# A change to a kernel

A Trainium2 kernel in raw Bass. Each change is traced through the code before it is run; then its result is given, and at the end why.

## The inputs

The reference program's inputs, by name, type and shape:

~~~text
x: float32 [4, 512, 256]
ctx_1024: float32 [4, 512, 256]
mask_Bx1xSxS2_ik1: int32 [4, 1, 512, 512]
L0_xattn_adj: float32 [512, 512]
L0_xattn_Wq: float32 [256, 256]
L0_xattn_bq: float32 [256]
L0_xattn_Wk: float32 [256, 256]
L0_xattn_bk: float32 [256]
L0_xattn_Wv: float32 [256, 256]
L0_xattn_bv: float32 [256]
L0_xattn_Wo: float32 [256, 256]
L0_xattn_bo: float32 [256]
L0_ffn_gate_w: float32 [16, 256]
L0_ffn_Wg: float32 [16, 1024, 256]
L0_ffn_Wu: float32 [16, 1024, 256]
L0_ffn_Wd: float32 [16, 256, 1024]
L0_ffn_Sg: float32 [512, 256]
L0_ffn_Su: float32 [512, 256]
L0_ffn_Sd: float32 [256, 512]
~~~

## The kernel

This version passes the check below. Parts that the changes do not touch are left out, as marked.

~~~python
from contextlib import ExitStack
import concourse.bass as bass
from concourse import mybir
ALU = mybir.AluOpType
ACT = mybir.ActivationFunctionType
F32 = mybir.dt.float32
F32R = mybir.dt.float32r
BF16 = mybir.dt.bfloat16
I32 = mybir.dt.int32
U32 = mybir.dt.uint32
AX = mybir.AxisListType
P = 128
EPS = 1e-5
MASKED = 1e30
LARGEST = 3e38
Q_PART = [0, 0, 0, 1, 1, 2]
K_PART = [0, 1, 2, 0, 1, 0]
PAIR_RUNS = [(0, 3), (3, 5), (5, 6)]
STORES = (len(Q_PART), 3)
BATCH_STEPS = 64
QK_RING = 3
SP_RING = 13
PT_RING = 22
LAG = 7
PV_AT, PV_EVERY = 5, 4
BY_VECTOR = (1, 3, 6, 8, 12, 14)
WARM = {"start": 15}
BY_TENSOR = 2
START = [(-15, "xT", 0, "act", 4), (-15, "xT", 1, "act", 5), (-13, "k", 0, "act", 3), (-11, "q", 0, "act", 6),
         (-10, "sk", 0, "act", 3), (-9, "sk", 1, "act", 4), (-8, "q", 1, "dve", 0), (-7, "sq", 0, "act", 5),
         (-6, "sq", 1, "act", 6)]
START_LATER = [(4, "k", 1, "dve"), (6, "v", 0, "dve"), (8, "v", 1, "dve"), (11, "v", 2, "dve"), (14, "v", 3, "dve")]
PROJECTIONS = [6, 8, 12, 15, 39, 42, 55, 57, 60, 63]
FIRST_PROJECTIONS = [17, 19, 22, 26]
DIVISION = 4
OUTPUTS = [22, 24, 26, 28, 31, 33, 45, 47, 49]
LAST_OUTPUTS = [21, 22, 23, 24, 25, 26, 31, 32, 34]
class Job:
    def __init__(self, step, kind, b, i, engine, edge, bank=None):
        self.first = step - (kind in "qk" and not edge)
        self.step, self.kind, self.b, self.i, self.engine = step, kind, b, i, engine
        self.edge, self.bank = edge, bank
def plan_jobs(B):
    jobs = []
    for b in range(B):
        at = BATCH_STEPS * (b - 1)
        if b == 0:
            jobs += [Job(step, kind, 0, i, engine, True, bank) for step, kind, i, engine, bank in START]
            jobs += [Job(step, kind, 0, i, engine, False) for step, kind, i, engine in START_LATER]
        else:
            steps = (FIRST_PROJECTIONS if b == 1 else PROJECTIONS[:4]) + PROJECTIONS[4:]
            kinds = [("xT", 0, "act"), ("xT", 1, "act"), ("q", 0, "dve"), ("k", 0, "dve"), ("q", 1, "dve"),
                     ("k", 1, "dve"), ("v", 0, "dve"), ("v", 1, "dve"), ("v", 2, "dve"), ("v", 3, "dve")]
            for step, (kind, i, engine) in zip(steps, kinds):
                jobs.append(Job(at + step, kind, b, i, engine, False))
        last = b == B - 1
        for g in range(4):
            jobs.append(Job(BATCH_STEPS * b + 16 * (g + 2) + DIVISION, "norm", b, g, "dve", last and g == 3))
        at = BATCH_STEPS * (b + 1)
        steps = LAST_OUTPUTS if last else OUTPUTS
        kinds = [("aT", 0, "act"), ("aT", 1, "act"), ("y", 0, "dve"), ("y", 1, "dve"), ("y", 2, "dve"),
                 ("y", 3, "dve"), ("xn2T", 0, "act"), ("xn2T", 1, "act"), ("lg", 0, "dve")]
        for step, (kind, i, engine) in zip(steps, kinds):
            jobs.append(Job(at + step, kind, b, i, engine, last))
    jobs.sort(key=lambda j: j.step)
    norms = [j for j in jobs if j.kind == "norm"]
    for j, before in zip(norms, [None] + norms):
        j.before_norm = before and (before.kind, before.b, before.i)
    done, held, edges = {"act": 0, "dve": 0}, {}, 0
    for n, j in enumerate(jobs):
        j.n = n
        done[j.engine] += 1
        j.done = done[j.engine]
        if j.bank is None:
            j.bank = 1 + edges % 2 if j.edge else 0
            edges += j.edge
        j.before = held.get(j.bank)
        held[j.bank] = j
    return jobs
def build(nc, x, ctxT, mask, adj, WqT, bq, WkT, bk, WvT, bv, WoT, bo, gateT, WgT, WuT, WdT,
          SgT, SuT, SdT, out):
    T, D = x.shape
    B = mask.shape[0]
    S = T // B
    H = 16
    DH = D // H
    E = gateT.shape[1]
    I = WgT.shape[2]
    IS = SgT.shape[1]
    C = 2 * T // E
    NT = T // P
    QT = S // P
    DC = D // P
    UNITS = B * H * QT
    FIRST = -16
    LAST = UNITS + 37
    x_v = x.rearrange("(n p) d -> p n d", p=P)
    out_v = out.rearrange("(n p) d -> p n d", p=P)
    jobs = plan_jobs(B)
    job = {(j.kind, j.b, j.i): j for j in jobs}
    norms = [(-16, 1, 0, 2, False), (10, 1, 1, 2, True)]
    norms += [(BATCH_STEPS * (b - 1) - 8, 1, b, 4, True) for b in range(2, B)]
    norms += [(BATCH_STEPS * (b + 1) + 36, 2, b, 4, True) for b in range(B - 1)]
    norms += [(BATCH_STEPS * B + 29, 2, B - 1, 2, True)]
    norms.sort()
    norm_n = {(which, b): n for n, (_, which, b, _, _) in enumerate(norms)}
    with ExitStack() as ctx:
        def sb(name, shape, dt, stack=ctx, side=None):
            return stack.enter_context(nc.sbuf_tensor(name, shape, dt, side=side))
        def sem(name):
            return ctx.enter_context(nc.semaphore(name))
        q_d = nc.dram_tensor("q_stacks", [B, H, len(Q_PART), DH, S], BF16, kind="Internal").ap()
        k_d = nc.dram_tensor("k_parts", [B, H, 3, DH, S], BF16, kind="Internal").ap()
        xn2_d = nc.dram_tensor("xn2_rows", [T, D], F32, kind="Internal").ap()
        ps_s = [ctx.enter_context(nc.psum_tensor(f"ps_s{i}", [P, 512], F32)) for i in range(3)]
        ps_t = [ctx.enter_context(nc.psum_tensor(f"ps_t{i}", [P, 512], F32)) for i in range(3)]
        ps_u = ctx.enter_context(nc.psum_tensor("ps_u", [P, 512], F32))
        ps_m = ctx.enter_context(nc.psum_tensor("ps_m", [P, 512], F32))
        ident = sb("ident", [P, P], F32)
        logits = sb("logits", [P, NT, E], F32)
        x1 = sb("x1", [P, NT, D], F32)
        same_e = sb("same_e", [P, P], F32)
        earlier = sb("earlier", [P, P], F32)
        slot_row = sb("slot_row", [P, C], BF16)
        att = ExitStack()
        late = ExitStack()
        ctx.enter_context(late)
        ctx.enter_context(att)
        xn2T = sb("xn2T", [P, DC, T], F32, late, "right")
        proj = ExitStack()
# ... lines 131 to 139 left out
        us = sb("us", [P, S], F32, proj, "right")
        rc = sb("rc", [P, QT, 4], F32, proj, "right")
        o_sb = sb("o_sb", [P, QT, D], F32, proj, "right")
        attnT = sb("attnT", [P, DC, S], F32, proj, "right")
        am0 = sb("am0", [P, QT, S], F32, att)
        va0 = sb("va0", [P, QT, H, 32], F32, att)
        wq, wk, wv = [sb(f"w_{n}", [P, DC, D], F32, att) for n in "qkv"]
        ctx_sb = sb("ctx_sb", [P, DC, S], F32, att)
        xlnT = sb("xlnT", [P, DC, S], F32, att)
        q32 = [sb(f"q32_{i}", [P, S], F32, att) for i in range(2)]
        parts = [sb(f"parts{i}", [P, 3, S], BF16, att) for i in range(2)]
        mk = [sb(f"mk{i}", [P, S], F32, att) for i in range(2)]
        bq_scaled = sb("bq_scaled", [P, DC], F32, att)
        bv_b = sb("bv_b", [P, D], F32, att)
        bqk = sb("bqk", [P, 2, DC], F32, att)
        am = [am0, sb("am1", [P, QT, S], F32, att)]
        qs = [sb(f"qs{i}", [96, 4, S], BF16, att) for i in range(QK_RING)]
        ks = [sb(f"ks{i}", [96, 4, S], BF16, att) for i in range(QK_RING)]
        va = [va0, sb("va1", [P, QT, H, 32], F32, att)]
        sp = [sb(f"sp{i}", [P, S], F32, att) for i in range(SP_RING)]
        mn = sb("mn", [P, SP_RING], F32, att)
        pt = [sb(f"pt{i}", [P, S], F32, att) for i in range(PT_RING)]
        att.close()
        NSEG = NT // 2
        IC = I // P
        PIECES = 4
        PIECE = DC * I // 2
        with ExitStack() as shr:
            sw_raw = [sb(f"sw_raw{j}", [P, DC * IS], F32, shr) for j in range(3)]
        with ExitStack() as shr:
            sw_lo = [sb(f"sw_lo{j}", [P, DC * IS], F32R, shr) for j in range(2)]
            sb("sw_down_place", [P, DC * IS], F32, shr)
            sw_hi = [sb(f"sw_hi{j}", [P, DC * IS], F32R, shr) for j in range(2)]
            sx_hi = [sb(f"sx_hi{i}", [P, DC, S], F32R, shr) for i in range(2)]
            probs = sb("probs", [P, 2, NSEG, E], F32, shr)
            soft = sb("soft", [P, NT, E], F32, shr)
            soft1 = sb("soft1", [P, 3, NT], F32, shr)
            sgl = [sb(f"sgl{i}", [P, S], F32, shr) for i in range(2)]
            shid = [sb(f"shid{i}", [P, IS // P, S], F32, shr) for i in range(2)]
            ptok = sb("ptok", [P, 2 * P], F32, shr)
            zeros = sb("zeros", [P, 2 * P], F32, shr)
            above = sb("above", [P, 2 * P], F32, shr)
            tied = sb("tied", [P, 2 * P], F32, shr)
            prefix = sb("prefix", [P, 2 * P], F32, shr)
            chosen = sb("chosen", [P, 2 * P], F32, shr)
        w_hi = [None, [sb(f"w_hi1_{j}", [P, PIECE], F32R) for j in range(PIECES)]]
        w_lo = [None, [sb(f"w_lo1_{j}", [P, PIECE], F32R) for j in range(PIECES)]]
        d_hi = [[sb(f"d_hi{i}_{j}", [P, PIECE], F32R) for j in range(2)] for i in range(2)]
        d_lo = [[sb(f"d_lo{i}_{j}", [P, PIECE], F32R) for j in range(2)] for i in range(2)]
# ... lines 189 to 221 left out
        for b in range(B):
            for i in range(4):
                slots.append(("up", b, i))
                if b and i in (1, 2):
                    slots.append(("dn", b - 1, 2 * (i - 1)))
        slots += [("dn", B - 1, 0), ("dn", B - 1, 2)]
        ROUNDS = 15
        SHARED_WEIGHTS = [UNITS - 10, UNITS + 2]
        SHARED_X = [UNITS - 4, UNITS + 6]
        EARLY = 2
        def passes_of(q):
            return 3 if slots[q // 4][0] == "up" else 4
        FILLED = [(UNITS + 18, "summed"), (UNITS + 20, "divided"), (UNITS + 22, "turned_out"), (UNITS + 29, "outputs"),
                  (UNITS + 32, "normed"), (UNITS + 36, "logits")]
        points = [("summed", 3), ("divided", 3), ("turned_out", 3), ("outputs", 15), ("normed", 3), ("logits", 9)]
        points += [(n, 9) for n in range(ROUNDS)] + [("ties", 9), ("order", 6), ("turned", 24)]
# ... lines 238 to 278 left out
        s_scat = sem("scattered")
        ps_i, ps_c, ps_d, ps_x = ps_s[0], ps_s[1], ps_s[2], ps_m
        ps_g = [ps_t[0], ps_t[1], ps_t[2], ps_u]
        ps_dn = [ps_d, ps_c]
        def ps_x_of(e):
            return ps_c if isinstance(e, int) and e == 0 else ps_x
        def out_half(e, ch):
            if e == E - 1:
                return (ps_dn[e % 2], ps_t[0])[ch][:, D * ch:D * ch + D], E + ch
            return ps_dn[e % 2][:, D * ch:D * ch + D], e + 1
        def low_part(eng, e, k, j):
            eng.wait_ge(s_whi, PIECES * e + j + 1)
            eng.tensor_tensor(w_lo[k][j][:, :], raw[j][:, :], w_hi[k][j][:, :].bitcast(F32), ALU.subtract).then_inc(s_wlo, 1)
        def bank_up(m):
            return ps_g[m % len(ps_g)]
        def ps_g_of(k, i):
            return ps_g[(IC * k + i) % len(ps_g)]
        def experts(eng, body):
            for e in range(4):
                body(e, e % 2, e // 2, False)
            with eng.Fori(2, E // 2 - 1) as p:
                for k in range(2):
                    body(2 * p + k, k, p, False)
            for k in range(2):
                body(E - 2 + k, k, E // 2 - 1, True)
# ... lines 304 to 316 left out
        s_cin = sem("ctx_in")
# ... lines 318 to 340 left out
        s_parts0 = sem("first_low_parts_ready")
        s_parts = sem("parts_ready")
        s_stored = [sem(f"parts_stored{i}") for i in range(2)]
        s_qkin = [sem(f"qk_in{i}") for i in range(QK_RING)]
        s_score = sem("score_ready")
        s_added = sem("masked_scores_ready")
        s_exp = sem("exp_ready")
        s_tr = sem("transposes_ready")
        s_eva = sem("pt_by_act")
        s_evd = sem("pt_by_dve")
        s_pv = sem("pv_ready")
        s_us = sem("us_ready")
        s_m = sem("job_filled")
        s_done = {"act": sem("job_emptied_by_act"), "dve": sem("job_emptied_by_dve")}
        s_xst = sem("xn2_stored")
        s_out = sem("out_stored")
        def by_act(s):
            return s % 16 not in BY_VECTOR
        act_before = [0]
        for s in range(LAG, UNITS + LAG):
            act_before.append(act_before[-1] + by_act(s))
        def products_of(n):
            return 4 * (n // 16) + n % 4 + 1
        def wait_moved(eng, s):
            n = s - LAG + 1
            if act_before[n]:
                eng.wait_ge(s_eva, act_before[n])
            if n - act_before[n]:
                eng.wait_ge(s_evd, n - act_before[n])
        def wait_job(eng, *key):
            j = job[key]
            eng.wait_ge(s_done[j.engine], j.done)
        def parts_made(eng, n):
            eng.wait_ge(*((s_parts0, 4 - 2 * n) if n < 2 else (s_parts, n - 1)))
        def mask_place(b, qt):
            n = QT * b + qt
            if 2 <= n < QT:
                return sp[SP_RING - 1 - n % 2], s_mask0[n - 2], 16
            n -= 2 * (b > 0)
            return mk[n % 2], s_mask[n % 2], 16 * (n // 2 + 1)
        selectors = [t[:, :].bitcast(BF16)[:, 0:3 * BY_TENSOR * 6 * DH].rearrange("p (k h c d) -> p k h c d", k=3, h=BY_TENSOR, d=DH)
                     for t in (sp[SP_RING - 4], sp[SP_RING - 3])]
        def bank(j):
            return (ps_m, ps_s[0], ps_s[1], ps_t[0], ps_t[1], ps_t[2], ps_u)[j.bank]
        block = ctx.enter_context(nc.Block())
        @block.sync
        def _(sp):
            def load_x(b):
                sp.dma_start(x1[:, QT * b:QT * b + QT, :], x_v[:, QT * b:QT * b + QT, :]).then_inc(s_x[b], 16)
            def load_ctx(b):
                if b:
                    wait_job(sp, "v", b - 1, 3)
                sp.dma_start(ctx_sb[:, :, :], ctxT.rearrange("(c p) t -> p c t", p=P)[:, :, S * b:S * b + S]).then_inc(s_cin, 16)
            def load_adj(b):
                if b >= 2:
                    sp.wait_ge(s_added, BATCH_STEPS * (b - 1))
                sp.dma_start(am[b % 2][:, :, :], adj.rearrange("(n p) k -> p n k", p=P)).then_inc(s_adj, 16)
            def load_first_adj(i):
                lo, hi = ((0, 1), (1, 2), (2, QT))[i]
                sp.dma_start(am[0][:, lo:hi, :], adj.rearrange("(n p) k -> p n k", p=P)[:, lo:hi, :]).then_inc(s_adj0[i], 16)
            def load_mask(b, qt):
                if b:
                    sp.wait_ge(s_am, QT * b + qt - 3)
                to, signal, _ = mask_place(b, qt)
                sp.dma_start(to[:, :].bitcast(I32), mask[b, P * qt:P * qt + P, :]).then_inc(signal, 16)
            def store_parts(b, k):
                n = 4 * b + k
                c, which = k // 2, k % 2
                parts_made(sp, n)
                HP = P // DH
                dst, kinds = (k_d, range(3)) if which else (q_d, Q_PART)
                for i, kind in enumerate(kinds):
                    sp.dma_start(dst[b, HP * c:HP * c + HP, i], parts[n % 2][:, kind, :]).then_inc(s_stored[n % 2], 16)
            def load_qk(G):
                b, g = G // 4, G % 4
                for i in range(2):
                    sp.wait_ge(s_stored[i], 16 * STORES[i] * (2 * b + g // 2 + 1))
                if G >= QK_RING:
                    sp.wait_ge(s_score, 16 * (G - QK_RING + 1))
                lo_h = 0 if G else BY_TENSOR
                sp.dma_start(qs[G % QK_RING][:, lo_h:4, :], q_d[b, 4 * g + lo_h:4 * g + 4].rearrange("h k d t -> (k d) h t")).then_inc(s_qkin[G % QK_RING], 16)
                for lo, hi in PAIR_RUNS:
                    src = k_d[b, 4 * g + lo_h:4 * g + 4, 0:hi - lo].rearrange("h k d t -> (k d) h t")
                    sp.dma_start(ks[G % QK_RING][DH * lo:DH * hi, lo_h:4, :], src).then_inc(s_qkin[G % QK_RING], 16)
# ... lines 425 to 439 left out
            load_x(1)
            for s in range(FIRST, LAST):
                if s == UNITS - 44:
                    sp.wait_ge(s_added, BATCH_STEPS * (B - 1))
                    sp.wait_ge(s_pv, 16 * (B - 1))
                    for t, src in zip(sw_raw, (SgT, SuT, SdT)):
                        src = src.rearrange("(c p) f -> p c f", p=P)
# ... lines 447 to 461 left out
                b, r = s // BATCH_STEPS + 1, s % BATCH_STEPS
                store_at = (17, 21, 44, 48) if b > 1 else (28, 32, 44, 48)
                if 0 < b < B:
                    if r == 1 and b > 1:
# ... lines 466 to 476 left out
                b = s // BATCH_STEPS - 1
                if b >= 0 and s % BATCH_STEPS == (31 if b == B - 1 else 44):
                    sp.wait_ge(s_xn, norm_n[2, b])
                    sp.dma_start(xn2_d.rearrange("(n p) d -> p n d", p=P)[:, QT * b:QT * b + QT, :], xn[:, :, :]).then_inc(s_xst, 16)
            def load(e, j):
                src = (WgT, WuT)[j % 2][e].rearrange("(c p) i -> p c i", p=P)[:, :, I // 2 * (j // 2):I // 2 * (j // 2) + I // 2]
                sp.dma_start(raw[j][:, :].rearrange("p (c i) -> p c i", c=DC), src).then_inc(s_raw[j], 16)
            def load_down(e, j):
                src = WdT[e].rearrange("(c p) d -> p c d", p=P)[:, IC // 2 * j:IC // 2 * j + IC // 2, :]
                if e:
                    sp.wait_ge(s_dlo, 2 * (e - 1) + j + 1)
                sp.dma_start(wd[j][:, :].rearrange("p (c d) -> p c d", d=D), src).then_inc(s_wd[j], 16)
# ... lines 489 to 507 left out
        def _(pool):
            chain = [0]
            def link(ins):
                chain[0] += 1
                ins.then_inc(s_pool, 1)
                pool.wait_ge(s_pool, chain[0])
# ... lines 514 to 528 left out
            for i in range(2):
                link(pool.memset(va[i][:, :, :, DH:32], 0.0))
                pool.memset(va[i][:, :, :, DH:DH + 1], 1.0).then_inc(s_setup, 1)
            pool.wait_ge(s_setup, 4)
            def rstd(n):
                pool.wait_ge(s_stat, n + 1)
                link(pool.tensor_scalar(rs[:, 1, :], mv[:, :, 1], EPS, None, ALU.add))
                pool.tensor_tensor(rs[:, 0, :], rs[:, 1, :], half[:, :], ALU.pow).then_inc(s_rstd, 1)
            def split(b, k):
                n = 4 * b + k
                wait_job(pool, "qk"[k % 2], b, k // 2)
                if n >= 2:
                    pool.wait_ge(s_stored[n % 2], 16 * STORES[n % 2] * (n // 2))
                if n in (2, 3):
                    wait_job(pool, ("sq", "sk")[n % 2], 0, BY_TENSOR - 1)
                q, p = q32[n % 2], parts[n % 2]
                link(pool.tensor_copy(p[:, 0, :], q[:, :]))
                link(pool.tensor_tensor(q[:, :], q[:, :], p[:, 0, :], ALU.subtract))
                link(pool.tensor_copy(p[:, 1, :], q[:, :]))
                pool.tensor_tensor(p[:, 2, :], q[:, :], p[:, 1, :], ALU.subtract).then_inc(s_parts, 1)
            def build_am(b, qt):
                m, signal, count = mask_place(b, qt)
                pool.wait_ge(signal, count)
                if b == 0:
                    pool.wait_ge(s_adj0[qt], 16)
                elif qt == 0:
                    pool.wait_ge(s_adj, 16 * b)
                a = am[b % 2][:, qt, :]
                link(pool.tensor_scalar(m[:, :], m[:, :].bitcast(I32), 0.0, MASKED, ALU.is_equal, ALU.mult))
                pool.tensor_tensor(a, m[:, :], a, ALU.subtract).then_inc(s_am, 1)
            def add_bias(b):
                if b == 0:
                    pool.wait_ge(s_ws, 16 * 3)
                pool.wait_ge(*((s_xn, norm_n[1, b]) if b else (s_xn0, QT)))
                for t in range(QT * b, QT * b + QT):
                    i = pool.tensor_tensor(x1[:, t, :], x1[:, t, :], bo_b[:, :], ALU.add)
                i.then_inc(s_xb, 1)
            def shared_x_low(b):
                pool.wait_ge(s_sxhi, b + 1)
                wait_job(pool, "lg", b, 0)
                x = xn2T[:, :, S * b:S * b + S]
                pool.tensor_tensor(sx_lo[:, :, S * b:S * b + S], x, sx_hi[b % 2][:, :, :].bitcast(F32), ALU.subtract).then_inc(s_sxlo, 1)
            lowered = [0]
            def low_slot():
                kind, b, i = slots[lowered[0]]
                lowered[0] += 1
                if kind == "up":
                    if i == 1 and b and b + 1 < B:
                        shared_x_low(b + 1)
            for s in range(FIRST, LAST):
                for n, (at, which, b, _, _) in enumerate(norms):
                    if at == s:
                        rstd(n)
                if s == UNITS + 25:
                    pool.wait_ge(s_us, 4 * B)
                    link(pool.iota(tok_int[:, :, :, :], [[P, 2], [2 * P, NSEG], [0, E]], base=0, channel_multiplier=0))
# ... lines 585 to 594 left out
                b, r = s // BATCH_STEPS + 1, s % BATCH_STEPS
                split_at = (12, 15, 38, 42) if b > 1 else (23, 27, 38, 42)
                if s == BATCH_STEPS * (B - 1) + 8:
                    for c in range(0, C, P):
# ... lines 599 to 622 left out
            def gather(e):
                pool.wait_ge(s_idx, e + 1)
                pool.wait_ge(s_xst, 16 * B)
                if e >= 2:
                    pool.wait_ge(s_xgt, e - 1)
                for ch in range(2):
                    pool.indirect_dma_start(out=xg[e % 2][:, ch, :], out_offset=None, in_=xn2_d,
                                            in_offset=bass.IndirectOffsetOnAxis(ap=idx[:, e, ch:ch + 1], axis=0)).then_inc(s_gath[e % 2], 16)
            def scatter(e):
                if e:
                    pool.wait_ge(s_scat, 32 * e)
                pool.wait_ge(s_out, 16 * B)
                for ch in range(2):
                    pool.wait_ge(s_eo, 2 * e + ch + 1)
                    pool.indirect_dma_start(out=out, out_offset=bass.IndirectOffsetOnAxis(ap=idx[:, e, ch:ch + 1], axis=0),
                                            in_=eo[e % 2][:, ch, :], in_offset=None,
                                            compute_op=ALU.add).then_inc(s_scat, 16)
            gather(0)
            gather(1)
            for e in range(E):
                if e >= 2:
                    scatter(e - 2)
                if e + 2 < E:
                    gather(e + 2)
            for e in range(E - 2, E):
                scatter(e)
            pool.wait_ge(s_scat, 32 * E)
        @block.scalar
        def _(act):
            def exp(u):
                act.wait_ge(s_added, u + 1)
                act.activation(sp[u % SP_RING][:, :], sp[u % SP_RING][:, :], ACT.Exp, bias=mn[:, u % SP_RING:u % SP_RING + 1], scale=-1.0).then_inc(s_exp, 1)
            def move_pt(s):
                act.wait_ge(s_tr, s - LAG + 1)
                n = s - LAG
                if n >= PT_RING:
                    act.wait_ge(s_pv, products_of(n - PT_RING))
                act.activation(pt[n % PT_RING][:, :], ps_t[s % 3][:, :], ACT.Copy).then_inc(s_eva, 1)
            def empty(j):
                act.wait_ge(s_m, j.n + 1)
                m = bank(j)
                if j.kind == "xT":
                    if j.b:
                        wait_job(act, "k", j.b - 1, 1)
                    i = act.activation(xlnT[:, j.i, :], m[:, :], ACT.Copy)
                if j.kind in ("sk", "sq"):
                    i = act.activation((qs, ks)[j.kind == "sk"][0][:, j.i, :], m[0:6 * DH, :], ACT.Copy)
                if j.kind == "aT":
                    if j.b:
                        wait_job(act, "lg", j.b - 1, 0)
                    i = act.activation(attnT[:, j.i, :], m[:, :], ACT.Copy)
                if j.kind == "xn2T":
                    i = act.activation(xn2T[:, j.i, S * j.b:S * j.b + S], m[:, :], ACT.Copy)
                if j.kind in "qk":
                    n = int(j.kind == "k")
                    act.wait_ge(*((s_bqk, 16 * 2) if n else (s_bqs, 1)))
                    bias, scale = (bqk[:, 1, 0:1], 1.0) if n else (bq_scaled[:, 0:1], -1.0 / DH ** 0.5)
                    act.activation(parts[n][:, 0, :], m[:, :], ACT.Identity, bias=bias, scale=scale).then_inc(s_high0, 1)
                    i = act.activation(q32[n][:, :], m[:, :], ACT.Identity, bias=bias, scale=scale)
                i.then_inc(s_done["act"], 1)
            def high_part(e, k, j):
                act.wait_ge(s_raw[j], 16 * (e + 1))
                if isinstance(e, int) and e == 1:
                    act.wait_ge(s_sdn, NT)
                act.activation(w_hi[k][j][:, :], raw[j][:, :], ACT.Copy).then_inc(s_whi, 1)
            def shared_x_high(b):
                if b >= 2:
                    act.wait_ge(s_up, 8 * (b - 1))
                act.activation(sx_hi[b % 2][:, :, :], xn2T[:, :, S * b:S * b + S], ACT.Copy).then_inc(s_sxhi, 1)
            def shared_weight_high(j):
                if j == 0:
                    act.wait_ge(s_swin, 16 * 3)
                    for kind, i in (("q", 1), ("k", 1), ("v", 3)):
                        wait_job(act, kind, B - 1, i)
                    parts_made(act, 4 * B - 1)
                act.activation(sw_hi[j][:, :], sw_raw[j][:, :], ACT.Copy).then_inc(s_sw, 1)
            taken = [0]
            def gelu_slot():
# ... lines 701 to 712 left out
            for s in range(FIRST, LAST):
                if 0 <= s - 1 < UNITS:
                    exp(s - 1)
                if LAG <= s - 1 < UNITS + LAG and by_act(s - 1):
                    move_pt(s - 1)
                G = (s - PV_AT - 1) // 16 - 1
                if (s - PV_AT) % 16 == 3 * PV_EVERY + 1 and 0 <= G < 4 * B:
                    act.wait_ge(s_pv, 4 * (G + 1))
                    if G:
                        act.wait_ge(s_m, job["norm", (G - 1) // 4, (G - 1) % 4].n + 1)
                    act.activation(us[:, :], ps_u[:, :], ACT.Copy).then_inc(s_us, 1)
                for j in jobs:
                    if j.step == s - 1 and j.engine == "act":
                        empty(j)
                if s in SHARED_WEIGHTS:
                    shared_weight_high(SHARED_WEIGHTS.index(s))
                if s in SHARED_X:
                    shared_x_high(SHARED_X.index(s))
                if s == UNITS + 30:
                    for _ in range(EARLY):
                        gelu_slot()
                if s == UNITS - 1:
                    act.wait_ge(s_softin, 1)
                    act.activation(soft[:, 0:NT - QT, :], soft[:, 0:NT - QT, :], ACT.Exp).then_inc(s_softex, 1)
            act.wait_ge(s_softin, 2)
            act.activation(soft[:, NT - QT:NT, :], soft[:, NT - QT:NT, :], ACT.Exp).then_inc(s_softex, 1)
            def copy_gathered(e, k):
                act.wait_ge(s_xgt, e + 1)
                act.activation(x_hi[k][:, :, :], ps_x_of(e)[:, :].rearrange("p (c t) -> p c t", c=DC), ACT.Copy).then_inc(s_xgc, 1)
            def down_high(e, k, j):
                act.wait_ge(s_wd[j], 16 * (e + 1))
                if e >= 2:
                    act.wait_ge(s_dn, e - 1)
                act.activation(d_hi[k][j][:, :], wd[j][:, :], ACT.Copy).then_inc(s_dhi, 1)
            def hidden_high(e, k, m):
                act.wait_ge(s_hid, IC * e + 2 * m + 2)
                act.activation(h_hi[k][:, 2 * m:2 * m + 2, :], hid[m % 2][:, :, :], ACT.Copy).then_inc(s_hhi, 1)
            def expert_out(e):
                act.wait_ge(s_idx, e + 1)
                if e == 0:
                    act.wait_ge(s_out, 16 * B)
                if e >= 2:
                    act.wait_ge(s_scat, 32 * (e - 1))
                for ch in range(2):
                    place, ready = out_half(e, ch)
                    act.wait_ge(s_dn, ready)
                    act.activation(eo[e % 2][:, ch, :], place, ACT.Copy,
                                   scale=wt[:, e, 1, ch:ch + 1]).then_inc(s_eo, 1)
            while taken[0] < len(slots):
# ... lines 762 to 784 left out
                hidden_high(e, k, IC // 2 - 1)
            expert_out(E - 1)
        @block.vector
        def _(dve):
            chain = [0]
            def link(ins):
                chain[0] += 1
                ins.then_inc(s_dve, 1)
                dve.wait_ge(s_dve, chain[0])
            def add_mask(u):
                b, qt = u // BATCH_STEPS, u % 4
                dve.wait_ge(s_score, u + 1)
                if u % BATCH_STEPS < QT:
                    dve.wait_ge(*((s_am0, u - 1) if 2 <= u < QT else (s_am, QT * b + qt + 1 - 2 * (b > 0))))
                if u >= SP_RING:
                    dve.wait_ge(s_tr, 4 * ((u - SP_RING) // 4 + 1))
                dve.tensor_tensor_reduce(sp[u % SP_RING][:, :], ps_s[u % 3][:, :], am[b % 2][:, qt, :], 1.0, LARGEST,
                                         ALU.add, ALU.min, mn[:, u % SP_RING:u % SP_RING + 1]).then_inc(s_added, 1)
            def move_pt(s):
                dve.wait_ge(s_tr, s - LAG + 1)
                n = s - LAG
                if n >= PT_RING:
                    dve.wait_ge(s_pv, products_of(n - PT_RING))
                dve.tensor_copy(pt[n % PT_RING][:, :], ps_t[s % 3][:, :]).then_inc(s_evd, 1)
            def statistics(n, b, t):
                if n == 1:
                    dve.wait_ge(s_xn0, QT)
                elif n:
                    dve.wait_ge(s_xn, n - 1)
                dve.bn_stats(stats[:, t, :], x1[:, QT * b + t, :]).then_inc(s_bn, 1)
            def aggregate(n):
                dve.wait_ge(s_bn, QT * (n + 1))
                for t in range(QT):
                    i = dve.bn_aggr(mv[:, t, :], stats[:, t, :])
                i.then_inc(s_stat, 1)
            def first_am(qt):
                m, signal, count = mask_place(0, qt)
                dve.wait_ge(signal, count)
                dve.wait_ge(s_adj0[2], 16)
                link(dve.tensor_scalar(m[:, :], m[:, :].bitcast(I32), 0.0, MASKED, ALU.is_equal, ALU.mult))
                dve.tensor_tensor(am[0][:, qt, :], m[:, :], am[0][:, qt, :], ALU.subtract).then_inc(s_am0, 1)
            def apply(n, b, t):
                if t == 0:
                    dve.wait_ge(s_rstd, n + 1)
                    link(dve.tensor_tensor(rs[:, 2, :], rs[:, 0, :], rs[:, 0, :], ALU.mult))
                    link(dve.scalar_tensor_tensor(rs[:, 2, :], rs[:, 2, :], -0.5, rs[:, 1, :], ALU.mult, ALU.mult))
                    link(dve.scalar_tensor_tensor(rs[:, 0, :], rs[:, 2, :], 1.5, rs[:, 0, :], ALU.add, ALU.mult))
                if t == 0 and n:
                    _, w, pb, _, _ = norms[n - 1]
                    dve.wait_ge(s_m, job["xT" if w == 1 else "xn2T", pb, 1].n + 1)
                    stored = sum(norm[1] == 2 for norm in norms[:n])
                    if stored:
# ... lines 837 to 839 left out
                if n == 0:
                    i.then_inc(s_xn0, 1)
                elif t == QT - 1:
                    i.then_inc(s_xn, 1)
            def empty(j):
                dve.wait_ge(s_m, j.n + 1)
                m, b, i = bank(j), j.b, j.i
                if j.kind in "qk":
                    k = 2 * i + (j.kind == "k")
                    n = 4 * b + k
                    parts_made(dve, n - 2)
                    which = int(j.kind == "k")
                    scale = -1.0 / DH ** 0.5 if j.kind == "q" else 1.0
                    last = dve.tensor_scalar(q32[n % 2][:, :], m[:, :], bqk[:, which, i:i + 1], scale, ALU.add, ALU.mult)
                if j.kind == "v":
                    if b >= 2:
                        dve.wait_ge(s_pv, 16 * (b - 1))
                    last = dve.tensor_tensor(va[b % 2][:, i, :, 0:DH], m[:, 0:D].rearrange("p (h d) -> p h d", h=H),
                                             bv_b[:, :].rearrange("p (h d) -> p h d", h=H), ALU.add)
                if j.kind == "norm":
                    mm = m[:, :].rearrange("p (q j r) -> p q j r", q=QT, r=32)
                    if b and i == 0:
                        dve.wait_ge(s_m, job["aT", b - 1, 1].n + 1)
                    if j.before_norm:
                        wait_job(dve, *j.before_norm)
                    link(dve.reciprocal(rc[:, :, :], mm[:, :, :, DH]))
                    last = dve.tensor_tensor(o_sb[:, :, 64 * i:64 * i + 64].rearrange("p q (j d) -> p q j d", d=DH),
                                             mm[:, :, :, 0:DH], rc[:, :, :].unsqueeze(3).to_broadcast([P, QT, 4, DH]), ALU.mult)
                if j.kind == "y":
                    if i == 0:
                        dve.wait_ge(s_xb, b + 1)
                    last = dve.tensor_tensor(x1[:, QT * b + i, :], m[:, 0:D], x1[:, QT * b + i, :], ALU.add)
                if j.kind == "lg":
                    turned = attnT[:, 0, 0:P]
                    link(dve.transpose(turned, m[:, 0:P]))
                    last = dve.tensor_copy(logits[:, QT * b:QT * b + QT, :], turned.rearrange("p (q e) -> p q e", e=32)[:, :, 0:E])
                last.then_inc(s_done["dve"], 1)
            def first_low_parts(kind):
                n = int(kind == "k")
                q, p, made = q32[n], parts[n], 2 * (n == 0)
                dve.wait_ge(s_high0, 2 - n)
                wait_job(dve, kind, 0, 0)
                link(dve.tensor_tensor(q[:, :], q[:, :], p[:, 0, :], ALU.subtract))
                dve.tensor_copy(p[:, 1, :], q[:, :]).then_inc(s_parts0, 1)
                dve.wait_ge(s_parts0, made + 1)
                dve.tensor_tensor(p[:, 2, :], q[:, :], p[:, 1, :], ALU.subtract).then_inc(s_parts0, 1)
            def shared_empty(kind, b, i):
                n = 4 * b + i
                if kind == "up":
# ... lines 889 to 892 left out
                    dve.tensor_tensor(shid[b % 2][:, i, :], bank_up(2 * n + 1)[:, :], sgl[n % 2][:, :], ALU.mult).then_inc(s_shid, 1)
                else:
                    for qt in (i, i + 1):
                        m = QT * b + qt
# ... lines 897 to 899 left out
            def empty_until(quarter):
                while 4 * (emptied[0] + 1) <= quarter:
                    shared_empty(*slots[emptied[0]])
                    emptied[0] += 1
            def soft_in(lo, hi):
                link(dve.tensor_reduce(soft1[:, 0, lo:hi], logits[:, lo:hi, :], AX.X, ALU.max))
                dve.tensor_tensor(soft[:, lo:hi, :], logits[:, lo:hi, :], soft1[:, 0, lo:hi].unsqueeze(2).to_broadcast([P, hi - lo, E]),
                                  ALU.subtract).then_inc(s_softin, 1)
            def soft_out(lo, hi, n):
                dve.wait_ge(s_softex, n)
                link(dve.tensor_reduce(soft1[:, 1, lo:hi], soft[:, lo:hi, :], AX.X, ALU.add))
                link(dve.reciprocal(soft1[:, 2, lo:hi], soft1[:, 1, lo:hi]))
                dve.tensor_tensor(probs[:, :, :, :].rearrange("p h s e -> p s h e")[:, lo // 2:hi // 2],
                                  soft[:, lo:hi, :].rearrange("p (s h) e -> p s h e", h=2),
                                  soft1[:, 2, lo:hi].rearrange("p (s h) -> p s h", h=2).unsqueeze(3).to_broadcast([P, (hi - lo) // 2, 2, E]),
                                  ALU.mult).then_inc(s_probs, 1)
            def round_bits():
                for c in range(3):
                    i = dve.memset(bits[:, 0, c:c + 1], (c + 1) << 28)
                link(i)
                for n in (1, 2, 4, 8):
                    link(dve.tensor_scalar(bits[:, n:2 * n, :], bits[:, 0:n, :], 2 * n, None, ALU.logical_shift_right))
                dve.memset(theta[:, :], 0.0)
            for s in range(FIRST, LAST):
                if s == -13:
                    dve.wait_ge(s_bqk, 16 * 2)
                    dve.tensor_scalar(bq_scaled[:, :], bqk[:, 0, :], -1.0 / DH ** 0.5, None, ALU.mult).then_inc(s_bqs, 1)
                if s == -11:
                    first_low_parts("k")
# ... lines 929 to 971 left out
            def then(ins):
                top[0] += 1
                ins.then_inc(s_top, 1)
                dve.wait_ge(s_top, top[0])
# ... lines 976 to 1015 left out
            then(dve.tensor_copy(rank[:, :, :], ps_i[:, 0:2 * P].rearrange("p (n e) -> p n e", e=E)))
            then(dve.tensor_scalar(half_of[:, :, :, 1], rank[:, :, :], float(P), None, ALU.is_gt))
            dve.tensor_scalar(half_of[:, :, :, 0], rank[:, :, :], float(P), None, ALU.is_le)
            then(dve.scalar_tensor_tensor(slot_of[:, :, :], half_of[:, :, :, 1], -float(P), rank[:, :, :], ALU.mult, ALU.add))
            def one_hot(e):
                if e >= 2:
                    dve.wait_ge(s_ri, e - 1)
                dve.tensor_tensor(routes_e[e % 2][:, :, :, :], route[:, :, e, :].unsqueeze(2).to_broadcast([P, NT, 2, 5]),
                                  half_of[:, :, e, :].unsqueeze(3).to_broadcast([P, NT, 2, 5]), ALU.mult)
                dve.tensor_tensor(hot[e % 2][:, :, :], slot_row[:, 0:P].unsqueeze(1).to_broadcast([P, NT, P]),
                                  slot_of[:, :, e].unsqueeze(2).to_broadcast([P, NT, P]), ALU.is_equal).then_inc(s_hot, 1)
            def take_routes(e):
                dve.wait_ge(s_ri, e + 1)
                dve.tensor_copy(rt[:, :, :], ps_i[:, 0:10].rearrange("p (c k) -> p c k", k=5)).then_inc(s_rt, 1)
                dve.wait_ge(s_rt, 2 * e + 1)
                dve.tensor_tensor(idx[:, e, :], rt[:, :, 0], rt[:, :, 1], ALU.add)
                dve.tensor_tensor(wt[:, e, 0, :], rt[:, :, 2], rt[:, :, 3], ALU.add).then_inc(s_rt, 1)
                dve.wait_ge(s_rt, 2 * e + 2)
                dve.tensor_tensor(wt[:, e, 1, :], wt[:, e, 0, :], rt[:, :, 4], ALU.add).then_inc(s_idx, 1)
            def gathered_low(e):
                dve.wait_ge(s_xgc, e + 1)
                dve.tensor_tensor(x_lo[e % 2][:, :, :], ps_x_of(e)[:, :].rearrange("p (c t) -> p c t", c=DC),
                                  x_hi[e % 2][:, :, :].bitcast(F32), ALU.subtract).then_inc(s_xlo, 1)
            def hidden(e, i):
                dve.wait_ge(s_gl, IC * e + i + 1)
                n = IC // 2 * e + i // 2
                if n >= 2 and i % 2 == 0:
                    dve.wait_ge(s_h, n - 1)
                dve.tensor_tensor(hid[i // 2 % 2][:, i % 2, :], ps_g_of(e % 2, i)[:, C:2 * C], gl[i % 2][:, :], ALU.mult).then_inc(s_hid, 1)
            def hidden_low(e, m):
                dve.wait_ge(s_hhi, IC // 2 * e + m + 1)
                dve.tensor_tensor(h_lo[e % 2][:, 2 * m:2 * m + 2, :], hid[m % 2][:, :, :],
                                  h_hi[e % 2][:, 2 * m:2 * m + 2, :].bitcast(F32), ALU.subtract).then_inc(s_h, 1)
            def down_low(e, j):
                dve.wait_ge(s_dhi, 2 * e + j + 1)
                dve.tensor_tensor(d_lo[e % 2][j][:, :], wd[j][:, :], d_hi[e % 2][j][:, :].bitcast(F32), ALU.subtract).then_inc(s_dlo, 1)
# ... lines 1052 to 1083 left out
        def _(pe):
            def score(u):
                G, h, qt = u // 16, (u // 4) % 4, u % 4
                if G == 0 and h < BY_TENSOR and qt == 0:
                    wait_job(pe, "sk", 0, h)
                    wait_job(pe, "sq", 0, h)
                if u == 4 * BY_TENSOR or (G and u % 16 == 0):
                    pe.wait_ge(s_qkin[G % QK_RING], 16 * 4 * (G // QK_RING + 1))
                if u >= 3:
                    pe.wait_ge(s_added, u - 2)
                pe.matmul(ps_s[u % 3][:, :], qs[G % QK_RING][:, h, P * qt:P * qt + P], ks[G % QK_RING][:, h, :],
                          start=True, stop=True).then_inc(s_score, 1)
            scored = [0]
            def scores_until(u):
                while scored[0] <= min(u, UNITS - 1):
                    score(scored[0])
                    scored[0] += 1
            def transposes(s):
                h, kt = (s - LAG) // 4, (s - LAG) % 4
                if kt == 0:
                    pe.wait_ge(s_exp, 4 * h + 4)
                if s - 3 >= LAG:
                    wait_moved(pe, s - 3)
                for qt in range(QT):
                    i = pe.transpose(ps_t[s % 3][:, P * qt:P * qt + P], sp[(4 * h + qt) % SP_RING][:, P * kt:P * kt + P], ident[:, :])
                i.then_inc(s_tr, 1)
            def pv(G, kt):
                if kt == 0 and G:
                    pe.wait_ge(s_us, G)
                if kt == 0 and G % 4 == 0:
                    wait_job(pe, "v", G // 4, 3)
                wait_moved(pe, 4 * (4 * G + 3) + LAG + kt)
                b, g = G // 4, G % 4
                for j in range(4):
                    i = pe.matmul(ps_u[32 * j:32 * j + 32, :], va[b % 2][:, kt, 4 * g + j, :], pt[(16 * G + 4 * j + kt) % PT_RING][:, :],
                                  start=(kt == 0), stop=(kt == 3))
                i.then_inc(s_pv, 1)
            def fill(j, s):
                m, b, i = bank(j), j.b, j.i
                if j.before and s == j.first:
                    pe.wait_ge(s_done[j.before.engine], j.before.done)
                if j.kind == "xT" and b == 0:
                    if i:
                        return
                    for t in range(QT):
                        pe.wait_ge(s_xn0, t + 1)
                        for c in range(DC):
                            last = pe.transpose(bank(job["xT", 0, c])[:, P * t:P * t + P], xn[:, t, P * c:P * c + P], ident[:, :])
                            if t == QT - 1 and c < DC - 1:
                                last.then_inc(s_m, 1)
                elif j.kind in ("xT", "xn2T"):
                    pe.wait_ge(s_xn, norm_n[1 if j.kind == "xT" else 2, b])
                    for t in range(QT):
                        last = pe.transpose(m[:, P * t:P * t + P], xn[:, t, P * i:P * i + P], ident[:, :])
                if j.kind in "qk":
                    if j.kind == "q" and b:
                        wait_job(pe, "xT", b, 1)
                    else:
                        pe.wait_ge(s_cin, 16 * (b + 1))
                    if b == 0 and i == 0:
                        pe.wait_ge(s_w if j.kind == "q" else s_wk, 16)
                    w, src = (wq, xlnT) if j.kind == "q" else (wk, ctx_sb)
                    for c in range(DC):
                        if (j.first, j.step)[c] == s:
                            if j.kind == "q" and b == 0 and i == 0:
                                wait_job(pe, "xT", 0, c)
                            last = pe.matmul(m[:, :], w[:, c, P * i:P * i + P], src[:, c, :], start=(c == 0), stop=(c == DC - 1))
                    if s < j.step:
                        return
                if j.kind in ("sk", "sq"):
                    n = int(j.kind == "sk")
                    if j.kind == "sk" and i == 0:
                        pe.wait_ge(s_sel, 1)
                    for kind in range(3):
                        if i == 0:
                            pe.wait_ge(*((s_parts0, 2 * (n == 0) + kind) if kind else (s_high0, 2 - n)))
                        last = pe.matmul(m[0:6 * DH, :], selectors[n][:, kind, i, :, :].rearrange("p c d -> p (c d)"), parts[n][:, kind, :],
                                         start=(kind == 0), stop=(kind == 2))
# ... lines 1162 to 1166 left out
                if j.kind == "norm":
                    pe.wait_ge(s_us, 4 * b + i + 1)
                    for t in range(QT):
                        last = pe.transpose(m[:, P * t:P * t + P], us[:, P * t:P * t + P], ident[:, :])
                if j.kind == "aT":
                    wait_job(pe, "norm", b, 3)
                    for t in range(QT):
                        last = pe.transpose(m[:, P * t:P * t + P], o_sb[:, t, P * i:P * i + P], ident[:, :])
                if j.kind == "y":
                    wait_job(pe, "aT", b, 1)
# ... lines 1177 to 1187 left out
            def keep_warm(n):
                for _ in range(n):
                    pe.matmul(ps_s[2][:, 0:P], ident[:, :], ident[:, :], start=True, stop=True)
            def exact(out, a_hi, a_lo, b_hi, b_lo, start, stop):
                pe.matmul(out, a_hi, b_hi, start=start, stop=False)
                pe.matmul(out, a_hi, b_lo, start=False, stop=False)
                return pe.matmul(out, a_lo, b_hi, start=False, stop=stop)
            def shared(kind, b, i, part):
                if kind == "up":
# ... lines 1197 to 1208 left out
                    if c == DC - 1:
                        last.then_inc(s_up, 1)
                else:
                    if b == 0 and i == 0 and part == 0:
                        pe.wait_ge(s_swin, 16 * 3)
# ... lines 1214 to 1224 left out
            def shared_quarters(point):
                for q in range(first_of[point], end_of[point]):
                    shared(*slots[q // 4], q % 4)
# ... lines 1228 to 1268 left out
            def routes(e, k):
                pe.wait_ge(s_hot, e + 1)
                if not isinstance(e, int) or e:
                    pe.wait_ge(s_idx, e)
                for n in range(NT):
                    i = pe.matmul(ps_i[:, 0:10], hot[k][:, n, :], routes_e[k][:, n, :, :].rearrange("p c k -> p (c k)"),
                                  start=(n == 0), stop=(n == NT - 1))
                i.then_inc(s_ri, 1)
            def turn_gathered(e, k, p):
                pe.wait_ge(s_gath[k], 32 * (p + 1))
                if not isinstance(e, int) or e:
                    pe.wait_ge(s_xlo, e)
                for c in range(DC):
                    for ch in range(2):
                        i = pe.transpose(ps_x_of(e)[:, C * c + P * ch:C * c + P * ch + P], xg[k][:, ch, P * c:P * c + P], ident[:, :])
                i.then_inc(s_xgt, 1)
# ... lines 1285 to 1349 left out
_OUTS = [((4, 512, 256), "float32")]
def kernel(**inputs):
# ... lines 1352 to 1369 left out
    args = [nc.dram_tensor(f"in_{k}", v.shape, _mybir.dt.from_np(v.dtype), kind="ExternalInput").ap()
            for k, v in arrays.items()]
    out = nc.dram_tensor("out_0", [x.shape[0] * x.shape[1], d], F32, kind="ExternalOutput").ap()
# ... lines 1373 to 1376 left out
~~~

## The check

Each version is built for the chip and then run in the instruction-level simulator with its race detector on. The run must end, and the outputs must be finite and agree with the reference within bounds. A version can fail by a data race, a semaphore race, a deadlock, NaN or inf, wrong values, a read of memory that it has not written, or a refusal by the build. The simulator fills memory that was never written with NaN and refuses most reads of bytes that still belong to an earlier tile. The race detector takes semaphore waits and drains, with what follows from them, as order. Queue order serves between TensorE's matmuls and transposes, except in the row-tile case below; on another engine it does not order a compute instruction's write after an earlier compute instruction's read, whatever the distance. It also counts as data races, when nothing orders them, two engines on one PSUM bank and 32-partition quadrant, reads included; two matmuls from different row tiles of one tiling mode into one bank and quadrant; and two Pool instructions in which different Q7 cores both read or both write the same 16 partitions, the cores being counted from each operand's start partition. A wait on an engine's compute instruction covers its earlier compute instructions. Most reads of SBUF or PSUM bytes last written under another tensor's name are refused, padding included.

## Change 1, to the kernel above

~~~diff
--- before.py
+++ after.py
@@ -20,7 +20,7 @@
 BATCH_STEPS = 64
 QK_RING = 3
 SP_RING = 13
-PT_RING = 22
+PT_SETS = 5
 LAG = 7
 PV_AT, PV_EVERY = 5, 4
 BY_VECTOR = (1, 3, 6, 8, 12, 14)
@@ -71,9 +71,11 @@
         j.n = n
         done[j.engine] += 1
         j.done = done[j.engine]
+        if j.bank is None and not j.edge:
+            continue
         if j.bank is None:
-            j.bank = 1 + edges % 2 if j.edge else 0
-            edges += j.edge
+            j.bank = 1 + edges % 2
+            edges += 1
         j.before = held.get(j.bank)
         held[j.bank] = j
     return jobs
@@ -158,7 +160,7 @@
         va = [va0, sb("va1", [P, QT, H, 32], F32, att)]
         sp = [sb(f"sp{i}", [P, S], F32, att) for i in range(SP_RING)]
         mn = sb("mn", [P, SP_RING], F32, att)
-        pt = [sb(f"pt{i}", [P, S], F32, att) for i in range(PT_RING)]
+        pt = [sb(f"pt{i}", [P, S], F32, att) for i in range(4 * PT_SETS)]
         att.close()
         NSEG = NT // 2
         IC = I // P
@@ -359,14 +361,38 @@
         act_before = [0]
         for s in range(LAG, UNITS + LAG):
             act_before.append(act_before[-1] + by_act(s))
-        def products_of(n):
-            return 4 * (n // 16) + n % 4 + 1
+        pt_place, pt_free_at = {}, {}
+        free_sets = [(list(range(4 * i, 4 * i + 4)), 0) for i in range(PT_SETS)]
+        for G in range(4 * B):
+            for h in range(4):
+                places, products = free_sets.pop(0)
+                for kt in range(4):
+                    pt_place[16 * G + 4 * h + kt], pt_free_at[16 * G + 4 * h + kt] = places[kt], products
+            for kt in range(4):
+                free_sets.append(([pt_place[16 * G + 4 * h + kt] for h in range(4)], 4 * G + kt + 1))
         def wait_moved(eng, s):
             n = s - LAG + 1
             if act_before[n]:
                 eng.wait_ge(s_eva, act_before[n])
             if n - act_before[n]:
                 eng.wait_ge(s_evd, n - act_before[n])
+        def wait_emptied(eng, user):
+            if isinstance(user, Job):
+                eng.wait_ge(s_done[user.engine], user.done)
+            elif user is not None:
+                wait_moved(eng, user)
+        turn_bank, turn_before = {}, {}
+        shared_banks = [(-1 - i, (ps_t[2], ps_t[1], ps_t[0], ps_m)[i], None) for i in range(4)]
+        for s in range(FIRST, LAST):
+            if LAG <= s < UNITS + LAG:
+                shared_banks.sort(key=lambda entry: entry[0])
+                _, turn_bank[s], turn_before[s] = shared_banks[0]
+                shared_banks[0] = (s + 2, turn_bank[s], s)
+            for j in jobs:
+                if j.bank is None and j.first == s:
+                    shared_banks.sort(key=lambda entry: entry[0])
+                    _, j.place, j.before = shared_banks[0]
+                    shared_banks[0] = (j.step + 3, j.place, j)
         def wait_job(eng, *key):
             j = job[key]
             eng.wait_ge(s_done[j.engine], j.done)
@@ -381,7 +407,7 @@
         selectors = [t[:, :].bitcast(BF16)[:, 0:3 * BY_TENSOR * 6 * DH].rearrange("p (k h c d) -> p k h c d", k=3, h=BY_TENSOR, d=DH)
                      for t in (sp[SP_RING - 4], sp[SP_RING - 3])]
         def bank(j):
-            return (ps_m, ps_s[0], ps_s[1], ps_t[0], ps_t[1], ps_t[2], ps_u)[j.bank]
+            return j.place if j.bank is None else (ps_m, ps_s[0], ps_s[1], ps_t[0], ps_t[1], ps_t[2], ps_u)[j.bank]
         block = ctx.enter_context(nc.Block())
         @block.sync
         def _(sp):
@@ -655,9 +681,9 @@
             def move_pt(s):
                 act.wait_ge(s_tr, s - LAG + 1)
                 n = s - LAG
-                if n >= PT_RING:
-                    act.wait_ge(s_pv, products_of(n - PT_RING))
-                act.activation(pt[n % PT_RING][:, :], ps_t[s % 3][:, :], ACT.Copy).then_inc(s_eva, 1)
+                if pt_free_at[n]:
+                    act.wait_ge(s_pv, pt_free_at[n])
+                act.activation(pt[pt_place[n]][:, :], turn_bank[s][:, :], ACT.Copy).then_inc(s_eva, 1)
             def empty(j):
                 act.wait_ge(s_m, j.n + 1)
                 m = bank(j)
@@ -803,9 +829,9 @@
             def move_pt(s):
                 dve.wait_ge(s_tr, s - LAG + 1)
                 n = s - LAG
-                if n >= PT_RING:
-                    dve.wait_ge(s_pv, products_of(n - PT_RING))
-                dve.tensor_copy(pt[n % PT_RING][:, :], ps_t[s % 3][:, :]).then_inc(s_evd, 1)
+                if pt_free_at[n]:
+                    dve.wait_ge(s_pv, pt_free_at[n])
+                dve.tensor_copy(pt[pt_place[n]][:, :], turn_bank[s][:, :]).then_inc(s_evd, 1)
             def statistics(n, b, t):
                 if n == 1:
                     dve.wait_ge(s_xn0, QT)
@@ -1102,10 +1128,9 @@
                 h, kt = (s - LAG) // 4, (s - LAG) % 4
                 if kt == 0:
                     pe.wait_ge(s_exp, 4 * h + 4)
-                if s - 3 >= LAG:
-                    wait_moved(pe, s - 3)
+                wait_emptied(pe, turn_before[s])
                 for qt in range(QT):
-                    i = pe.transpose(ps_t[s % 3][:, P * qt:P * qt + P], sp[(4 * h + qt) % SP_RING][:, P * kt:P * kt + P], ident[:, :])
+                    i = pe.transpose(turn_bank[s][:, P * qt:P * qt + P], sp[(4 * h + qt) % SP_RING][:, P * kt:P * kt + P], ident[:, :])
                 i.then_inc(s_tr, 1)
             def pv(G, kt):
                 if kt == 0 and G:
@@ -1115,13 +1140,13 @@
                 wait_moved(pe, 4 * (4 * G + 3) + LAG + kt)
                 b, g = G // 4, G % 4
                 for j in range(4):
-                    i = pe.matmul(ps_u[32 * j:32 * j + 32, :], va[b % 2][:, kt, 4 * g + j, :], pt[(16 * G + 4 * j + kt) % PT_RING][:, :],
+                    i = pe.matmul(ps_u[32 * j:32 * j + 32, :], va[b % 2][:, kt, 4 * g + j, :], pt[pt_place[16 * G + 4 * j + kt]][:, :],
                                   start=(kt == 0), stop=(kt == 3))
                 i.then_inc(s_pv, 1)
             def fill(j, s):
                 m, b, i = bank(j), j.b, j.i
-                if j.before and s == j.first:
-                    pe.wait_ge(s_done[j.before.engine], j.before.done)
+                if s == j.first:
+                    wait_emptied(pe, j.before)
                 if j.kind == "xT" and b == 0:
                     if i:
                         return
~~~

### Trace

1. Hunks in order.
 - `PT_RING = 22` becomes `PT_SETS = 5`; `pt` shrinks from 22 to 20 tiles of [P, S] F32.
 - `plan_jobs`: a job with `bank is None` that is not an edge keeps `bank` None and sets no `before`; edge jobs still alternate banks 1 and 2.
 - `products_of` goes; `pt_place`, `pt_free_at` (s_pv counts) come from a queue of sets.
 - `wait_emptied`, `turn_bank`, `turn_before` and `j.place`, `j.before` come from a four-entry list of ps_t[0..2] and ps_m.
 - `bank(j)`, both `move_pt`, `transposes`, `pv` and `fill` use those names.

2. pt places. B = 4 (T = 2048, S = 512), so G runs over 0..15. For G = 0 the four h take sets 0..3 with products 0; places are 4h + kt. After it, set kt holds [kt, 4+kt, 8+kt, 12+kt], freed at kt + 1. The queue is then {16..19} at 0, followed by freed sets at 1, 2, 3, 4. G = 1: h = 0 takes 16..19 at 0, h = 1 takes [0,4,8,12] at 1, h = 2 at 2, h = 3 at 3; one set freed at 4 remains. G = 2: h = 0 takes the set freed at 4, h = 1 the one freed at 5. Each freed set contains the four tiles that product (G, kt) reads, `16 * G + 4 * j + kt` for j 0..3, exactly. `s_pv` is incremented once per `pv`, on the last of four matmuls, and 4G + kt + 1 is its count after it. TensorE matmuls complete in program order, so the count covers all four reads. Writes wait for it on either engine.

3. Can that wait deadlock? Tile n = 16G + 4h + kt is moved at s = n + 7. For G = 1, h = 1, s = 27 it needs product 1, that is pv(0, 0). By the act line, `(s - PV_AT) % 16 == 3 * PV_EVERY + 1` with G = (s − 6)//16 − 1 marks the us copy: s = 34 for G = 0, waiting for s_pv 4. So the last product is issued near s = 33 and kt falls at about 21, 25, 29, 33 (`PV_AT, PV_EVERY = 5, 4`; the PE loop itself is left out). pv(0,0) at 21 needs moves to s = 4·3 + 7 + 0 = 19. pv(0,1) at 25 needs 20; pv(0,2) at 29 needs 21; pv(0,3) at 33 needs 22. Tile places: h = 1 of G = 1 is moved at 27..30 and needs product 1 (21); h = 2 at 31..34 needs product 2 (25); h = 3 at 35..38 needs 3 (29). G = 2, h = 0 at 39..42 needs 4 (33); h = 1 at 43 needs 5 (37). All freeing products precede by six steps. pv(1,0) at 37 needs the move at 16·1 + 12 + 7 = 35, already issued. The pattern repeats every 16 steps with the same one-set surplus. No cycle here.

4. Turn banks. Entries are (available, bank, user); sort is stable on key. Start: keys −1 ps_t[2], −2 ps_t[1], −3 ps_t[0], −4 ps_m. Non-edge jobs begin at s = 4: b = 0 `k` i = 1 has step 4 and first 3 (kind in "qk", not edge).
 s = 3: it takes ps_m, key 4 + 3 = 7. s = 6 `v` 0 takes ps_t[0] (−3), key 9. s = 7: transposes take ps_t[1] (−2), key 9. s = 8: transposes take ps_t[2] (−1), key 10; `v` 1 at 8 takes ps_m (7), key 11, before the k job. s = 9: keys are ps_t[0] 9, ps_t[1] 9, ps_t[2] 10, ps_m 11; one of the 9s is taken.
 Question: does `kind in "qk"` catch others? "xT", "sk", "v" are not substrings of "qk", so no.

5. Clash with explicit START banks. `START` names banks 3..6 = ps_t[0], ps_t[1], ps_t[2], ps_u: xT 0 in ps_t[0], xT 1 in ps_t[1], k 0 in ps_t[0], q 0 in ps_u, sk 0 ps_t[0], sk 1 ps_t[1], q 1 in bank 0 = ps_m, sq 0 ps_t[2], sq 1 ps_u. These are not in the shared list: initial `user` is None. So the first shared user of each bank waits on nothing from `before`.
 Before the change, `k` 1 (bank 0) had `before` = q 1 in ps_m, done by dve. Now `k` 1's place is ps_m with before None. Does another wait order the matmul of `k` 1 at s = 3 after q 1's dve empty? Its fill waits only on `s_cin`. q 1 is emptied by `q32[0]` write, counted in s_done["dve"] = 1.
 PE waits before s = 3 on dve: `score(u)` waits `s_added >= u - 2` for u ≥ 3. Score u = 3 at PE waits s_added 1, which is dve's add_mask(0); if that dve instruction follows q 1's empty on the dve queue, the wait covers earlier ones. q 1's empty belongs to step −8; add_mask(0) comes at s ≥ 0. The dve loop and PE loop bodies are left out, so the order rests on the structure: act runs exp(s − 1) and empty at step − 1.

6. Is score(3) issued before k 1's first matmul at s = 3? The PE body is left out; the constants `scores_until(u)` suggests a score per step or ahead. If scores precede jobs at s = 3, score(3) waits s_added ≥ 1. Also, sq 0 and sq 1's fills follow split parts of q 0, not q 1. Independently, score(0) waits on `sk`, `sq` by act only. Thus act-side work covers ps_t banks: sq 0 (ps_t[2]) and sk 0, 1 are waited by score(0..4) through `wait_job(pe, "sk"/"sq", 0, h)`. The act queue's s_done counts cover xT, k 0, sk. sq 1's wait comes with score(4).

7. Which shared users touch ps_t first? `v` 0 at s = 6 in ps_t[0]: last used by sk 0, PE waited sk 0 at score(0). ps_t[1] at s = 7: sk 1, waited at score(4); transposes at 7 also wait s_exp ≥ 4, and exps are issued on act after step −8 jobs. ps_t[2] at s = 8: sq 0, waited at score(0). ps_m at s = 3: q 1, by the vector engine, closed only through s_added.

8. Was the old transposition protected otherwise? Formerly s = 7, 8, 9 had no wait either, so ps_t needed the same cover; ps_m did have `before`. q 1's dve completion is implied if any of: s_parts0 by dve after empty. `first_low_parts("q")` runs near s = −9, before sq; its dve place relative to q 1 at −8 is unprinted. The sk/sq scheme: sq fills at −7 and −6 wait s_parts0 up to 4, produced by first_low_parts("q"), possibly before q 1's empty.
 With exp(0) on act at s = 1, add_mask(0) must be issued by dve near s = 0. Scores run three banks deep: for exp(s − 1) at s, score(s − 1) by step s − 1 or s. At PE step 3, score(3) is expected in the scheduled order, since `scores_until(s)` fits u = s and transposes at s = 7 need s_exp 4. Its s_added 1 wait closes ps_m if the score comes first in the step and q 1's empty precedes add_mask(0) on the dve queue; score(2) has no s_added wait.

9. Order within fill. `if s == j.first: wait_emptied(pe, j.before)`; a two-step job keeps its place until step + 3, and first = step − 1 means both halves lie in one reservation. `j.place` is set in the loop over jobs with `first == s`; every non-edge job has first between 3 and LAST? The last b = 3 jobs that are not edge: norms g 0..2 at 192 + 36..; all below LAST = 256 + 37. Edge jobs keep banks 1, 2. All get a place.

10. Does the planning order within a step agree with PE's? Planner: transposes at s first, then jobs with first == s. A reservation is expired by key, not checked against s; a bank whose key exceeds s can still be picked, as smallest. If a job at s got the bank that transposes at s just took, key s + 2 would have to be the smallest of four; others would need s + 2 or more. Load: a two-step job holds keys up to step + 3, transposes s, s − 1 hold s + 2, s + 1. The list is ordered by key, so the oldest is chosen, and the user is waited for.
 If PE issues jobs before transposes at one step, they use different banks and `before` refers to earlier steps, except at a q/k second half: job first at s on bank X, transposes at s + 1 cannot take X (key first + 4) unless three others are larger. At s + 1 the largest others are s + 2 and s + 1, both smaller than s + 4. Closed.

11. Deadlock through `before` = job: transposes at s wait on the job's empty, issued by act or dve at step + 1, and key step + 3 leaves three steps. A norm job's dve empty may wait on an earlier norm, `wait_job(dve, *j.before_norm)`, and on PE through s_m of aT, both earlier. The dve `v` empty waits s_pv 16(b − 1), long past. act `xT` empty waits `k` of b − 1. Parts waits rest on pool and stores, as before. A job emptied late only stalls transposes at about step + 3, and pool split needs no PE work beyond. No cycle appears.
 `wait_moved(pe, user)` waits for both engines' counts up to user; user is at least two steps old and its moves depend on s_pv already issued (step 3).

12. End of the attention phase. `ps_m` now holds transposes near s = 256..262, and `ps_x = ps_m`, `ps_g = ps_t..., ps_u` are reused by the shared experts and routing. Former waits covered ps_t: the last moves are covered by pv(15, kt) with wait_moved up to s = 4·63 + 7 + 3 = 262, all transposes. Non-edge jobs may now be in ps_t; shared "up" slots start only after them, with late norm and y jobs of b = 2 (`at` = 192, OUTPUTS to 241) and norms g = 0..2 of b = 3 at 228, 244, 260. The norm at 260 may sit in ps_t; norm g = 3 is at 276, whose dve empty follows, and `aT` waits norm 3. The shared slot's own bank waits are partly left out; EARLY act gelu slots come at UNITS + 30 = 286, after aT at 277. PE's "up" quarters begin with FILLED "summed" at UNITS + 18 = 274, where the norm at 260 has been emptied by dve at 261; the ordering wait is on unprinted lines. norm g = 3's `s_us` wait reaches act, whose copy at s = 274 waits `s_m` of norm (3, 2), which is filled, not emptied.
 Question: does PE's first "up" into ps_t[0..2] follow dve's read of norm (3, 2)? Its lines 1197–1208 are left out. pv and wait_moved prove dve moves through s = 262, and 262 % 16 = 6 is in BY_VECTOR; that dve copy is queued after the norm empty at 261 or so. A wait on s_evd at that count covers earlier dve instructions. pv(15, 3) takes it. Closed for `norm` 260.

13. Weighing. The pt queue, shared banks, tile sizes (smaller) and operands (all F32 banks) hold: PSUM tensors are unchanged and each is read by act or dve only. The riskiest new access is `k` 1's matmul into ps_m at s = 3 with `before` None; it closes by `pe.wait_ge(s_added, u - 2)` if score(3) precedes it in the unprinted PE step and q 1's empty precedes add_mask(0) on the dve queue. The forecast is a pass, with a data race on ps_m as the remaining doubt.

Verdict before the run: it passes the check (chance of passing: 71 in 100).

### Result

The version failed with a data race.

~~~text
PsumBankConflict: PSUM bank conflict (core 0): PE WRITE(ps_m) and the earlier DVE READ(ps_m) both use PSUM bank 7, partitions 0-31, and nothing orders them: the earlier instruction is DVE instruction #29 and engine PE is only synchronized with DVE instructions through #28.
Prior Instruction I-3270 : DVE TensorScalarPtr wait:S[first_low_parts_ready]>=4 out=[dt.float32@q32_0_set:[[512, 128], [1, 512]]] in=[dt.float32@ps_m_set:[[512, 128], [1, 512]], dt.float32@bqk_set+1:[[4, 128], [1, 1]], -0.25] op0=AluOpType.add reverse0=False op1=AluOpType.mult reverse1=False apply_transpose=False is_tensor_scalar_addr=False is_scalar_tensor_tensor=False is_tensor_tensor_scan=False negate_second_output=False  update:S[job_emptied_by_dve]++1
Current Instruction I-5956 :  PE Matmult wait:S[ctx_in]>=16 out=[dt.float32@ps_m_set:[[512, 128], [1, 512]]] in=[dt.float32@ctx_sb_set:[[1024, 128], [1, 512]], dt.float32@w_k_set+128:[[512, 128], [1, 128]]] start_tensor_calc=True stop_tensor_calc=False tile_size=(128, 128) tile_position=(0, 0) 
~~~

## Trying a fix

Step 5 names this fault; the closures in steps 6 and 13 fail. TensorScalarPtr #29 is `q` 1's emptying of ps_m; the Matmult is `k` 1's, and PE is synchronized only through #28. `shared_banks` needs each bank's last START job, ps_t's too, in place of `None`.

~~~diff
--- before.py
+++ after.py
@@ -383,5 +383,6 @@
                 wait_moved(eng, user)
         turn_bank, turn_before = {}, {}
-        shared_banks = [(-1 - i, (ps_t[2], ps_t[1], ps_t[0], ps_m)[i], None) for i in range(4)]
+        shared_banks = [(-1, ps_t[2], job["sq", 0, 0]), (-2, ps_t[1], job["sk", 0, 1]),
+                        (-3, ps_t[0], job["sk", 0, 0]), (-4, ps_m, job["q", 0, 1])]
         for s in range(FIRST, LAST):
             if LAG <= s < UNITS + LAG:
~~~

`k` 1 now waits for job_emptied_by_dve at 1, the wait it had before the change, so its matmul follows the emptying of ps_m. The ps_t waits name ACT jobs of steps -10 to -7, before their users at 6 to 8, so no cycle is expected. Places and keys stay the same. The remaining risk is a second fault hidden by this one, likely where later phases reuse ps_t or ps_m on left-out lines; a pass is more probable. Chance of passing: 87 in 100.

The patched version passed the check.

The run confirms that seeding the planner with earlier users cures the fault; the patched version was not run on a chip. It gives up nothing of the change. Only the `ps_m` wait is shown to be needed: the three `ps_t` waits were not tested alone and likely repeat what `score` waits for. "closures in steps 6 and 13" is inexact: step 6 only asks whether the score comes first; steps 8 and 13 close on it.

## Why change 1 failed

The deciding rule, in the check and the Trainium skill's PSUM page, is that two engines must be ordered on one bank and quadrant. Before the change `j.before = held.get(j.bank)` gave `k` 1 its wait on `q` 1. That page says the chip neither stalls nor arbitrates, so an overlap would be harmful, as would a matmul that overwrites `q` 1 unread.

The trace in hindsight. Steps 5 to 8 reached the exact pair. Step 7 says `ps_m` was "closed only through s_added", and step 13 forecast a pass on that condition, although the order of score(3) and k 1's first matmul in step 3 rests on left-out lines. The run shows that no wait of PE before that matmul covered q 1's empty.

The printed code gave reason to doubt it. `fill` had carried its own wait on q 1, and the diff removed it. The other late DVE cover in print, `s_parts0` at 4, is what q 1's empty itself waits for, so it cannot cover that empty. Step 8 left open whether `first_low_parts("q")` precedes q 1's empty; `parts_made(dve, n - 2)` with n = 2 settles that it does.

Step 5 also misreads two banks: xT 0 names bank 4, which is `ps_t[1]`, and xT 1 names bank 5, `ps_t[2]`. Step 8 also gives both sq fills the `s_parts0` wait; under `if i == 0` only sq 0's fill has it.

To carry over. When a change moves PSUM banks from a fixed assignment to a planned pool, check each bank's initial "previous user" against jobs that used it before the pool starts. An incidental wait counts as a replacement for a dropped one only if the code shows that it comes before the new access and covers the earlier one.
